# A change to a kernel

A Trainium2 kernel in raw Bass. Each change is traced through the code before it is run; then its result is given, and at the end why.

## The inputs

From the reference program:

~~~python
kernel_name = 'mk_flamingo_gated_d1_seqx_r8_3b777a'
~~~

The reference program's inputs, by name, type and shape:

~~~text
x: float32 [4, 256, 128]
ctx_2048: float32 [4, 256, 256]
mask_BxS2_fk1: float32 [4, 256]
g_xattn: float32 [1]
g_ffn: float32 [1]
L0_xattn_W_src: float32 [256, 256]
L0_xattn_b_src: float32 [256]
L0_xattn_W_tgt: float32 [128, 128]
L0_xattn_b_tgt: float32 [128]
L0_xattn_W_out: float32 [128, 256]
L0_xattn_b_out: float32 [128]
L0_ffn_router_w: float32 [128, 8]
L0_ffn_router_b: float32 [8]
L0_ffn_w1: float32 [8, 128, 1024]
L0_ffn_b1: float32 [8, 1024]
L0_ffn_w2: float32 [8, 512, 128]
L0_ffn_b2: float32 [8, 128]
~~~

## The kernel

This version passes the check below.

~~~python
import concourse.bass as bass
from concourse import mybir
from contextlib import ExitStack
B, S, D, F = 4, 256, 128, 256
H, HD = 8, 16
HP = 32
G, HG = 2, 4
P = 128
N = B * S
NT = N // P
E, HID = 8, 512
ROUTED = NT + E - 1
HC = HID // P
PAY = D + 1
EPS = 1e-5
MASKED = -2.0 ** 100
NOWHERE = 4 * N
A_WK, A_BQK, A_MASK, A_GATES, A_END = 0, 512, 516, 524, 526
B_ID, B_WQ, B_RW, B_RB, B_TRI, B_THR, B_PRI, B_ROW, B_TILE, B_TROW = 0, 128, 384, 392, 400, 528, 592, 600, 616, 736
B_END = 751
C_WV, C_WOX, C_WOA, C_BV, C_BO, C_END = 0, 256, 384, 512, 640, 768
assert B_TROW + ROUTED == B_END
def build(nc, x, ctxT, mask3, pack_a, pack_b, pack_c, w1, b1, w2, b2, out):
    f32, f32r, bf16, i32 = mybir.dt.float32, mybir.dt.float32r, mybir.dt.bfloat16, mybir.dt.int32
    ALU, ACT, AX = mybir.AluOpType, mybir.ActivationFunctionType, mybir.AxisListType
    ds = bass.ds
    slots = nc.dram_tensor("slots", (E * N + P, PAY), f32).ap()
    x1_dram = nc.dram_tensor("x1_dram", (N, D), f32).ap()
    with ExitStack() as ctx:
        def sb(name, shape, dt=f32):
            return ctx.enter_context(nc.sbuf_tensor(name, shape, dt))
        def sem(name):
            return ctx.enter_context(nc.semaphore(name))
        b_sb = sb("b_sb", [P, B_END])
        ident = b_sb[:, B_ID:B_ID + P]
        wq_sb = b_sb[:, B_WQ:B_WQ + G * P]
        rw_sb, rb_sb = b_sb[:, B_RW:B_RW + E], b_sb[:, B_RB:B_RB + E]
        c_sb = sb("c_sb", [P, C_END])
        wv_sb = c_sb[:, C_WV:C_WV + 2 * D].rearrange("p (f d) -> p f d", f=2)
        wox_sb, woa_sb = c_sb[:, C_WOX:C_WOX + D], c_sb[:, C_WOA:C_WOA + D]
        bv_sb, bo_sb = c_sb[:, C_BV:C_BV + D], c_sb[:, C_BO:C_BO + D]
        m_sb = sb("m_sb", [3, N + 2 * P + 2])
        mask3_sb, clear3_sb = m_sb[:, 0:N], m_sb[:, N + 2 * P:N + 2 * P + 2]
        sel3_sb = m_sb[:, N:N + 2 * P].rearrange("a (s p) -> a s p", s=2)
        maskcol_sb = sb("maskcol_sb", [P, NT])
        tg = sb("tg", [P, 2])
        warm = sb("warm", [1, 2])
        w1_sb = sb("w1_sb", [P, E * 2 * HID])
        w2_sb = sb("w2_sb", [P, E * HC * D])
        b2_sb = sb("b2_sb", [P, E * D])
        tri_bf = sb("tri_bf", [P, P], bf16)
        ones_bf = sb("ones_bf", [P, P], bf16)
        ones_f = sb("ones_f", [P, E])
        half_neg = sb("half_neg", [P, NT])
        stats = sb("stats", [P, NT, 6])
        mv = sb("mv", [P, NT, 2])
        veps = sb("veps", [P, NT])
        rstd = sb("rstd", [P, NT])
        stats2 = sb("stats2", [P, NT, 6])
        mv2 = sb("mv2", [P, NT, 2])
        veps2 = sb("veps2", [P, NT])
        rstd2 = sb("rstd2", [P, NT])
        xnT = sb("xnT", [P, N])
        k1 = sb("k1", [P, G, N])
        q1 = sb("q1", [P, G, N])
        k1r = sb("k1r", [P, G, N], f32r)
        q1r = sb("q1r", [P, G, N], f32r)
        vpad = sb("vpad", [P, NT, H, HP])
        negmax = sb("negmax", [P, 2, G, 2, P])
        q2 = sb("q2", [P, 2, G, S])
        x1 = sb("x1", [P, NT, D])
        qbd = sb("qbd", [P, 2, G, HG, S])
        probs = sb("probs", [P, G, 2, HG, S])
        o_sb = sb("o_sb", [P, G * S])
        rec = sb("rec", [P, 4, HG])
        attn = sb("attn", [P, 2, G, HG * HD])
        attnT = sb("attnT", [P, S])
        bot = sb("bot", [P, D])
        pay = sb("pay", [P, NT, PAY])
        xn2T = sb("xn2T", [P, S])
        xb = sb("xb", [P, NT, D])
        early = sb("early", [P, E * 2 * HID])
        b1_sb = early
        taken = [0]
        def carve(*shape):
            n = 1
            for d in shape:
                n *= d
            v = early[:, taken[0]:taken[0] + n]
            taken[0] += n
            return v.rearrange("p (a b) -> p a b", a=shape[0]) if len(shape) == 2 else v
        ctx_sb, maskkq, xn, x_sb = carve(2, N), carve(2, N), carve(NT, D), carve(NT, D)
        bmv, a_sb = carve(NT, D), carve(A_END)
        wk_sb = a_sb[:, A_WK:A_WK + 2 * G * P].rearrange("p (f o) -> p f o", f=2)
        bqk_sb = a_sb[:, A_BQK:A_BQK + 2 * G].rearrange("p (s g) -> p s g", s=2)
        assert taken[0] <= E * 2 * HID
        mask3b = probs[0:3, 0, 0, :, :].rearrange("p a b -> p (a b)")
        mask3t = q2[0:3, :, :, :].rearrange("p a b c -> p (a b c)")
        gsb, asb = k1[:, 0, :].rearrange("p (a b) -> p a b", a=2), k1[:, 1, :].rearrange("p (a b) -> p a b", a=2)
        sg, u = q1[:, 0, :].rearrange("p (a b) -> p a b", a=2), q1[:, 1, :].rearrange("p (a b) -> p a b", a=2)
        gT = xb[:, :, :].rearrange("p t d -> p (t d)").rearrange("p (a b) -> p a b", a=2)
        lg = sb("lg", [P, 2, E])
        lmax = sb("lmax", [P, 2])
        hit = sb("hit", [P, 2, E])
        key = sb("key", [P, 2, E])
        kmax = sb("kmax", [P, 2])
        onehot = sb("onehot", [P, NT, E], bf16)
        before = sb("before", [P, NT + 1, E], bf16)
        over = sb("over", [P, E, E])
        ntile = sb("ntile", [P, E])
        ends = sb("ends", [P, E])
        place = sb("place", [P, 2, E])
        placed = sb("placed", [P, 2, E])
        posf = sb("posf", [P, 2])
        pos = sb("pos", [P, NT], i32)
        past = sb("past", [P, ROUTED, E])
        npast = sb("npast", [P, ROUTED])
        expert = sb("expert", [P, ROUTED], i32)
        skip = sb("skip", [P, E])
        skipped = sb("skipped", [P, ROUTED, E])
        rowsum = sb("rowsum", [P, ROUTED])
        rowplus = sb("rowplus", [P, ROUTED])
        first_row = sb("first_row", [P, ROUTED], i32)
        fill = sb("fill", [P, PAY])
        xs = sb("xs", [P, 2, PAY])
        ids = sb("ids", [P, ROUTED], i32)
        x1g = sb("x1g", [P, 2, D])
        xT = sb("xT", [P, 2, P])
        yb = sb("yb", [P, 2, D])
        res = sb("res", [P, 2, D])
        bank = [ctx.enter_context(nc.psum_tensor(f"bank{i}", [P, 512], f32)) for i in range(8)]
        x_in, ctx_in, mask_in, a_in, b_in, c_in = map(sem, "x_in ctx_in mask_in a_in b_in c_in".split())
        w1_in, w2_in, b1_in = map(sem, "w1_in w2_in b1_in".split())
        pool_set, chain, pchain, achain = map(sem, "pool_set dve_step pool_step act_step".split())
        mask3_rdy, mask_ps, mask_rdy, var_rdy, rstd_rdy, xn_rdy = map(
            sem, "mask3_rdy mask_ps mask_rdy var_rdy rstd_rdy xn_rdy".split())
        xnT_ps, xnT_rdy, kq_ps, kq_rdy, kqr_rdy, v_ps, v_rdy, bmv_rdy, tg_rdy, xb_rdy = map(
            sem, "xnT_ps xnT_rdy kq_ps kq_rdy kqr_rdy v_ps v_rdy bmv_rdy tg_rdy xb_rdy".split())
        s1_ps, max_rdy, mt_ps, q2_rdy, qbd_rdy, s2_ps, exp_rdy, av_ps, o_rdy = map(
            sem, "s1_ps max_rdy mt_ps q2_rdy qbd_rdy s2_ps exp_rdy av_ps o_rdy".split())
        sum_ps, attn_rdy, proj_ps, var2_rdy, rstd2_rdy, xn2_rdy, xn2T_ps, xn2T_rdy, lg_ps, lg_rdy, hot_rdy = map(
            sem, "sum_ps attn_rdy proj_ps var2_rdy rstd2_rdy xn2_rdy xn2T_ps xn2T_rdy lg_ps lg_rdy hot_rdy".split())
        rank_ps, pos_rdy, expert_rdy, row_rdy, filled, id_rdy, sent, b2t_rdy, x1_rdy, x1_out, maskcol_rdy, col_rdy = map(
            sem, "rank_ps pos_rdy expert_rdy row_rdy filled id_rdy sent b2t_rdy x1_rdy x1_out maskcol_rdy col_rdy".split())
        oT_ps, norm_rdy, aT_ps = map(sem, "oT_ps norm_rdy aT_ps".split())
        ids_rdy, yb_rdy = sem("ids_rdy"), sem("yb_rdy")
        x1g_in = [sem("x1g_in0"), sem("x1g_in1")]
        xs_in = [sem("xs_in0"), sem("xs_in1")]
        out_done = [sem("out_done0"), sem("out_done1")]
        xT_ps, xT_rdy, hg_ps, ha_ps, g_rdy, a_rdy, sg_rdy, u_rdy, gT_ps, gT_rdy, y_ps, fin_rdy = map(
            sem, "xT_ps xT_rdy hg_ps ha_ps g_rdy a_rdy sg_rdy u_rdy gT_ps gT_rdy y_ps fin_rdy".split())
        block = ctx.enter_context(nc.Block())
        first_steps, loop_steps, last_steps = range(-2, 3), 5, range(13, ROUTED + 1)
        def steps(eng, step):
            for s in first_steps:
                step(s, s % 2, s // 2)
            with eng.Fori(0, loop_steps) as it:
                step(it * 2 + 3, 1, it + 1)
                step(it * 2 + 4, 0, it + 2)
            for s in last_steps:
                step(s, s % 2, s // 2)
        def is_tile(i):
            return not isinstance(i, int) or 0 <= i < ROUTED
        def is_first(i):
            return isinstance(i, int) and i == 0
        def later(i, lag):
            return not isinstance(i, int) or i >= lag
        @block.sync
        def _(sp):
            sp.dma_start(x_sb, x.rearrange("(t p) d -> p t d", p=P)).then_inc(x_in, 16)
            for half in range(2):
                cols = slice(half * 512, half * 512 + 512)
                sp.dma_start(ctx_sb[:, :, cols], ctxT.rearrange("(f p) t -> p f t", p=P)[:, :, cols]).then_inc(ctx_in, 16)
            sp.dma_start(c_sb[:, :], pack_c).then_inc(c_in, 16)
            sp.dma_start(w1_sb[:, :].rearrange("p (e f) -> p e f", e=E), w1.rearrange("e p f -> p e f")).then_inc(w1_in, 16)
            sp.dma_start(w2_sb[:, :].rearrange("p (e c d) -> p e c d", e=E, c=HC),
                         w2.rearrange("e (c p) d -> p e c d", p=P)).then_inc(w2_in, 16)
            sp.wait_ge(v_rdy, NT)
            sp.wait_ge(kq_rdy, 8)
            sp.wait_ge(xb_rdy, 1)
            sp.dma_start(b1_sb[:, :], b1.rearrange("e f -> (e f)").partition_broadcast(P)).then_inc(b1_in, 16)
            sp.dma_start(b2_sb[:, :], b2.rearrange("e f -> (e f)").partition_broadcast(P)).then_inc(b1_in, 16)
            for b in range(B):
                sp.wait_ge(x1_rdy, b + 1)
                sp.dma_start(x1_dram[b * S:(b + 1) * S, :].rearrange("(t p) d -> p t d", p=P),
                             x1[:, 2 * b:2 * b + 2, :]).then_inc(x1_out, 16)
            sp.wait_ge(row_rdy, 1)
            sp.wait_ge(sent, 16 * NT)
            def load(i, par):
                r = sp.value_load(first_row[0:1, ds(i, 1)], min_val=0, max_val=E * N)
                if later(i, 2):
                    sp.wait_ge(xT_ps, i - 1)
                    sp.wait_ge(ids_rdy, i - 1)
                sp.dma_start(xs[:, par, :], slots[ds(r, P), :]).then_inc(xs_in[par], 16)
            load(0, 0)
            load(1, 1)
            def step(s, par, half):
                if is_tile(s + 2) and later(s, 0):
                    load(s + 2, par)
            steps(sp, step)
            for par in range(2):
                sp.wait_ge(out_done[par], 16 * ((ROUTED + 1 - par) // 2))
        @block.gpsimd
        def _(pool):
            nc.gpsimd.memset(ones_bf[:, :], 1.0).then_inc(pool_set, 1)
            nc.gpsimd.memset(half_neg[:, :], -0.5).then_inc(pool_set, 1)
            nc.gpsimd.memset(fill[:, 0:D], 0.0).then_inc(pool_set, 1)
            nc.gpsimd.iota(fill[:, D:PAY].bitcast(i32), pattern=[[0, 1]], base=NOWHERE,
                           channel_multiplier=0).then_inc(pool_set, 1)
            nc.gpsimd.iota(pay[:, :, D:PAY].bitcast(i32), pattern=[[P, NT], [0, 1]], base=0,
                           channel_multiplier=1).then_inc(id_rdy, 1)
            def inverse_roots(n0, n1, var, tmp, root, ready, value, done):
                pool.wait_ge(ready, value)
                nc.gpsimd.tensor_scalar(tmp[:, n0:n1], var[:, n0:n1, 1], EPS, None, ALU.add).then_inc(pchain, 1)
                pchained[0] += 1
                pool.wait_ge(pchain, pchained[0])
                nc.gpsimd.tensor_tensor(root[:, n0:n1], tmp[:, n0:n1], half_neg[:, n0:n1], ALU.pow).then_inc(done, 1)
            pchained = [0]
            pool.wait_ge(pool_set, 4)
            inverse_roots(0, NT, mv, veps, rstd, var_rdy, 1, rstd_rdy)
            nc.gpsimd.memset(negmax[:, :, :, :, :], 0.0).then_inc(pool_set, 1)
            nc.gpsimd.memset(vpad[:, :, :, HD:HD + 1], 1.0).then_inc(pool_set, 1)
            nc.gpsimd.memset(vpad[:, :, :, HD + 1:HP], 0.0).then_inc(pool_set, 1)
            nc.gpsimd.memset(qbd[:, :, :, :, :], 0.0).then_inc(pool_set, 1)
            nc.gpsimd.memset(before[:, 0, :], 0.0).then_inc(pool_set, 1)
            nc.gpsimd.memset(ones_f[:, :], 1.0).then_inc(pool_set, 1)
            pool.wait_ge(a_in, 16)
            nc.gpsimd.tensor_copy(maskcol_sb[:, :], a_sb[:, A_MASK:A_MASK + NT]).then_inc(maskcol_rdy, 1)
            pool.wait_ge(c_in, 16)
            pool.wait_ge(maskcol_rdy, 1)
            nc.gpsimd.tensor_tensor(bmv, bv_sb.unsqueeze(1).broadcast_to([P, NT, D]),
                                    maskcol_sb[:, :].unsqueeze(2).broadcast_to([P, NT, D]), ALU.mult).then_inc(bmv_rdy, 1)
            pool.wait_ge(tg_rdy, 1)
            nc.gpsimd.tensor_scalar(bot[:, :], bo_sb, tg[:, 0:1], None, ALU.mult).then_inc(pchain, 1)
            pchained[0] += 1
            pool.wait_ge(pchain, pchained[0])
            pool.wait_ge(x_in, 16)
            nc.gpsimd.tensor_tensor(xb[:, :, :], x_sb, bot[:, :].unsqueeze(1).broadcast_to([P, NT, D]), ALU.add).then_inc(xb_rdy, 1)
            pool.dma_start(slots.rearrange("(i p) d -> p i d", p=P),
                           fill[:, :].unsqueeze(1).broadcast_to([P, E * N // P + 1, PAY])).then_inc(filled, 16)
            pool.wait_ge(b_in, 16)
            nc.gpsimd.tensor_copy(tri_bf[:, :], b_sb[:, B_TRI:B_TRI + P]).then_inc(pool_set, 1)
            for b in range(B):
                inverse_roots(2 * b, 2 * b + 2, mv2, veps2, rstd2, var2_rdy, b + 1, rstd2_rdy)
                if b == 0:
                    pool.wait_ge(b1_in, 32)
                    nc.gpsimd.tensor_scalar(b2_sb[:, :], b2_sb[:, :], tg[:, 1:2], None, ALU.mult).then_inc(b2t_rdy, 1)
                    pool.wait_ge(filled, 16)
                    pool.wait_ge(id_rdy, 1)
                pool.wait_ge(pos_rdy, b + 1)
                for t in range(2 * b, 2 * b + 2):
                    pool.indirect_dma_start(out=slots, out_offset=bass.IndirectOffsetOnAxis(ap=pos[:, t:t + 1], axis=0),
                                            in_=pay[:, t, :], in_offset=None).then_inc(sent, 16)
            nc.gpsimd.memset(x1g[:, :, :], 0.0).then_inc(pchain, 1)
            pool.wait_ge(pchain, pchained[0] + 1)
            pool.wait_ge(x1_out, 16 * B)
            def step(s, par, half):
                i = s + 1
                if is_tile(i):
                    pool.wait_ge(xs_in[1 - par], 16 * (i // 2 + 1))
                    nc.gpsimd.tensor_copy(ids[:, i:i + 1], xs[:, 1 - par, D:PAY].bitcast(i32)).then_inc(ids_rdy, 1)
                    pool.wait_ge(ids_rdy, i + 1)
                    if later(i, 2):
                        pool.wait_ge(fin_rdy, i - 1)
                    pool.indirect_dma_start(out=x1g[:, 1 - par, :], out_offset=None, in_=x1_dram,
                                            in_offset=bass.IndirectOffsetOnAxis(ap=ids[:, i:i + 1], axis=0),
                                            bounds_check=N - 1, oob_is_err=False).then_inc(x1g_in[1 - par], 16)
                i = s - 1
                if is_tile(i):
                    pool.wait_ge(fin_rdy, i + 1)
                    pool.indirect_dma_start(out=out, out_offset=bass.IndirectOffsetOnAxis(ap=ids[:, i:i + 1], axis=0),
                                            in_=res[:, 1 - par, :], in_offset=None, bounds_check=N - 1,
                                            oob_is_err=False).then_inc(out_done[1 - par], 16)
            for s in range(-2, ROUTED + 1):
                step(s, s % 2, s // 2)
        @block.scalar
        def _(act):
            act.dma_start(m_sb[:, :], mask3).then_inc(mask_in, 16)
            act.dma_start(a_sb, pack_a).then_inc(a_in, 16)
            act.dma_start(b_sb[:, :], pack_b).then_inc(b_in, 16)
            act.wait_ge(pool_set, 1)
            nc.scalar.activation(warm[:, 0:1], ones_bf[0:1, 0:1], ACT.Exp).then_inc(achain, 1)
            for side in range(2):
                act.wait_ge(mask_ps, side + 1)
                for half in range(2):
                    nc.scalar.activation(maskkq[:, side, half * 512:half * 512 + 512], bank[4 + 2 * side + half][:, :],
                                         ACT.Copy).then_inc(mask_rdy, 1)
            for half in range(2):
                act.wait_ge(xnT_ps, half + 1)
                nc.scalar.activation(xnT[:, half * 512:half * 512 + 512], bank[half][:, :], ACT.Copy).then_inc(xnT_rdy, 1)
            act.wait_ge(a_in, 16)
            nc.scalar.activation(tg[:, :], a_sb[:, A_GATES:A_GATES + 2], ACT.Tanh).then_inc(tg_rdy, 1)
            for n, (side, g, half) in enumerate(BLOCKS):
                src, dst = ((k1, k1r), (q1, q1r))[side]
                act.wait_ge(kq_rdy, n + 1)
                nc.scalar.activation(dst[:, g, half * 512:half * 512 + 512], src[:, g, half * 512:half * 512 + 512],
                                     ACT.Copy).then_inc(kqr_rdy, 1)
            act.wait_ge(pool_set, 10)
            def spread_queries(b):
                act.wait_ge(q2_rdy, b + 1)
                if b >= 2:
                    act.wait_ge(s2_ps, 8 * (b - 1))
                for j in range(HG):
                    nc.scalar.activation(qbd[HP * j:HP * (j + 1), b % 2, :, j, :], q2[HP * j:HP * (j + 1), b % 2, :, :],
                                         ACT.Copy).then_inc(qbd_rdy, 1)
            def exponentials(b, g):
                if b >= 1:
                    act.wait_ge(av_ps, 2 * (b - 1) + g + 1)
                for n in range(4):
                    st, hf = n // 2, n % 2
                    m = 8 * b + 4 * g + n
                    act.wait_ge(s2_ps, m + 1)
                    nc.scalar.activation(probs[:, g, st, 2 * hf:2 * hf + 2, :].rearrange("p j t -> p (j t)"),
                                         bank[4 + m % 2][:, :], ACT.Exp, scale=HD ** -0.5).then_inc(exp_rdy, 1)
            for b in range(B + 1):
                if b < B:
                    spread_queries(b)
                    exponentials(b, 0)
                if b >= 1:
                    act.wait_ge(aT_ps, b)
                    if b >= 2:
                        act.wait_ge(proj_ps, b - 1)
                    nc.scalar.activation(attnT[:, :], bank[7][:, 0:S], ACT.Copy).then_inc(attn_rdy, 1)
                if b < B:
                    exponentials(b, 1)
                    act.wait_ge(av_ps, 2 * b + 2)
                    if b >= 1:
                        act.wait_ge(oT_ps, b)
                    nc.scalar.activation(o_sb[:, :], bank[6][:, :], ACT.Copy).then_inc(o_rdy, 1)
                if b == B - 1:
                    nc.scalar.activation(warm[:, 1:2], ones_bf[0:1, 0:1], ACT.Sigmoid).then_inc(achain, 1)
                if b >= 1:
                    act.wait_ge(xn2T_ps, b)
                    nc.scalar.activation(xn2T[:, :], bank[7][:, 256:512], ACT.Copy).then_inc(xn2T_rdy, 1)
            def step(s, par, half):
                i = s + 1
                if is_tile(i):
                    act.wait_ge(g_rdy, i + 1)
                    if later(i, 2):
                        act.wait_ge(u_rdy, i - 1)
                    nc.scalar.activation(sg[:, 1 - par, :], gsb[:, 1 - par, :], ACT.Sigmoid).then_inc(sg_rdy, 1)
                i = s + 2
                if is_tile(i):
                    act.wait_ge(xT_ps, i + 1)
                    if later(i, 2):
                        act.wait_ge(ha_ps, i - 1)
                    nc.scalar.activation(xT[:, par, :], bank[4][:, 0:P], ACT.Copy).then_inc(xT_rdy, 1)
                i = s
                if is_tile(i):
                    act.wait_ge(gT_ps, i + 1)
                    if later(i, 2):
                        act.wait_ge(y_ps, i - 1)
                    nc.scalar.activation(gT[:, par, :], bank[5][:, :], ACT.Copy).then_inc(gT_rdy, 1)
            steps(act, step)
        @block.vector
        def _(dve):
            linked = [0]
            def link(ins):
                ins.then_inc(chain, 1)
                linked[0] += 1
                dve.wait_ge(chain, linked[0])
            dve.wait_ge(mask_in, 16)
            link(nc.vector.tensor_scalar(mask3t[:, :], mask3_sb[:, :], 0.0, clear3_sb[:, 0:1], ALU.is_equal, ALU.mult))
            nc.vector.scalar_tensor_tensor(mask3b[:, :], mask3_sb[:, :], clear3_sb[:, 1:2], mask3t[:, :],
                                           ALU.mult, ALU.add).then_inc(mask3_rdy, 1)
            dve.wait_ge(x_in, 16)
            for t in range(NT):
                last = nc.vector.bn_stats(stats[:, t, :], x_sb[:, t, :])
                if t < NT - 1:
                    last.then_inc(chain, 1)
                    linked[0] += 1
            link(last)
            for t in range(NT):
                last = nc.vector.bn_aggr(mv[:, t, :], stats[:, t, :])
            last.then_inc(var_rdy, 1)
            dve.wait_ge(var_rdy, 1)
            dve.wait_ge(rstd_rdy, 1)
            for t in range(NT):
                nc.vector.tensor_scalar(xn[:, t, :], x_sb[:, t, :], mv[:, t, 0:1], rstd[:, t:t + 1],
                                        ALU.subtract, ALU.mult).then_inc(xn_rdy, 1)
            def keys_queries(n):
                side, g, half = BLOCKS[n]
                cols = slice(half * 512, half * 512 + 512)
                dve.wait_ge(kq_ps, n + 1)
                nc.vector.scalar_tensor_tensor((k1, q1)[side][:, g, cols], bank[KQ_BANK[n]][:, :],
                                               bqk_sb[:, 1 - side, g:g + 1], maskkq[:, side, cols],
                                               ALU.add, ALU.mult).then_inc(kq_rdy, 1)
            def values():
                dve.wait_ge(bmv_rdy, 1)
                for t in range(NT):
                    dve.wait_ge(v_ps, t // 4 + 1)
                    nc.vector.scalar_tensor_tensor(vpad[:, t, :, 0:HD],
                                                   bank[V_BANK[t // 4]][:, t % 4 * D:t % 4 * D + D].rearrange("p (h d) -> p h d", h=H),
                                                   maskcol_sb[:, t:t + 1], bmv[:, t, :].rearrange("p (h d) -> p h d", h=H),
                                                   ALU.mult, ALU.add).then_inc(v_rdy, 1)
            def maxima(b, g):
                if b >= 2 and g == 0:
                    dve.wait_ge(mt_ps, b - 1)
                for j in range(HG):
                    dve.wait_ge(s1_ps, (2 * b + g) * HG + j + 1)
                    nc.vector.tensor_reduce(negmax[:, b % 2, g, :, HP * j + HD], bank[j][:, :].rearrange("p (t s) -> p t s", t=2),
                                            AX.X, ALU.max, negate=True).then_inc(max_rdy, 1)
            def normalise(b):
                dve.wait_ge(oT_ps, b + 1)
                o = bank[7][:, :].rearrange("p (n j c) -> p n j c", n=4, j=HG)
                link(nc.vector.reciprocal(rec[:, :, :], o[:, :, :, HD]))
                if b >= 1:
                    dve.wait_ge(aT_ps, b)
                for g in range(G):
                    nc.vector.tensor_tensor(attn[:, :, g, :].rearrange("p t (j d) -> p t j d", j=HG),
                                            o[:, 2 * g:2 * g + 2, :, 0:HD],
                                            rec[:, 2 * g:2 * g + 2, :].unsqueeze(3).broadcast_to([P, 2, HG, HD]),
                                            ALU.mult).then_inc(norm_rdy, 1)
            def residual(b):
                dve.wait_ge(proj_ps, b + 1)
                dve.wait_ge(xb_rdy, 1)
                nc.vector.scalar_tensor_tensor(x1[:, 2 * b:2 * b + 2, :],
                                               bank[7][:, 0:2 * D].rearrange("p (t d) -> p t d", t=2), tg[:, 0:1],
                                               xb[:, 2 * b:2 * b + 2, :], ALU.mult, ALU.add).then_inc(x1_rdy, 1)
                dve.wait_ge(x1_rdy, b + 1)
                nc.vector.bn_stats(stats2[:, 2 * b, :], x1[:, 2 * b, :]).then_inc(chain, 1)
                linked[0] += 1
                link(nc.vector.bn_stats(stats2[:, 2 * b + 1, :], x1[:, 2 * b + 1, :]))
                nc.vector.bn_aggr(mv2[:, 2 * b, :], stats2[:, 2 * b, :])
                nc.vector.bn_aggr(mv2[:, 2 * b + 1, :], stats2[:, 2 * b + 1, :]).then_inc(var2_rdy, 1)
            def second_norm(b):
                dve.wait_ge(var2_rdy, b + 1)
                dve.wait_ge(rstd2_rdy, b + 1)
                for t in range(2 * b, 2 * b + 2):
                    nc.vector.tensor_scalar(pay[:, t, 0:D], x1[:, t, :], mv2[:, t, 0:1], rstd2[:, t:t + 1],
                                            ALU.subtract, ALU.mult).then_inc(xn2_rdy, 1)
            def route(b):
                dve.wait_ge(lg_ps, b + 1)
                nc.vector.tensor_tensor(lg[:, :, :], bank[7][:, 0:2 * E].rearrange("p (t e) -> p t e", t=2),
                                        rb_sb[:, :].unsqueeze(1).broadcast_to([P, 2, E]), ALU.add).then_inc(lg_rdy, 1)
                dve.wait_ge(lg_rdy, b + 1)
                link(nc.vector.tensor_reduce(lmax[:, :], lg[:, :, :], AX.X, ALU.max))
                link(nc.vector.tensor_tensor(hit[:, :, :], lg[:, :, :], lmax[:, :].unsqueeze(2).broadcast_to([P, 2, E]), ALU.is_equal))
                link(nc.vector.tensor_tensor(key[:, :, :], hit[:, :, :],
                                             b_sb[:, B_PRI:B_PRI + E].unsqueeze(1).broadcast_to([P, 2, E]), ALU.mult))
                link(nc.vector.tensor_reduce(kmax[:, :], key[:, :, :], AX.X, ALU.max))
                nc.vector.tensor_tensor(onehot[:, 2 * b:2 * b + 2, :], key[:, :, :],
                                        kmax[:, :].unsqueeze(2).broadcast_to([P, 2, E]), ALU.is_equal).then_inc(hot_rdy, 1)
            def places(b):
                dve.wait_ge(hot_rdy, b + 1)
                for t in range(2 * b, 2 * b + 2):
                    nc.vector.tensor_tensor(before[:, t + 1, :], before[:, t, :], onehot[:, t, :], ALU.add).then_inc(col_rdy, 1)
                    dve.wait_ge(col_rdy, t + 1)
                dve.wait_ge(rank_ps, b + 1)
                link(nc.vector.tensor_tensor(place[:, :, :], bank[7][:, 32:32 + 2 * E].rearrange("p (t e) -> p t e", t=2),
                                             b_sb[:, B_ROW:B_ROW + 2 * E].rearrange("p (t e) -> p t e", t=2), ALU.add))
                link(nc.vector.tensor_tensor(placed[:, :, :], place[:, :, :], onehot[:, 2 * b:2 * b + 2, :], ALU.mult))
                link(nc.vector.tensor_reduce(posf[:, :], placed[:, :, :], AX.X, ALU.add))
                nc.vector.tensor_copy(pos[:, 2 * b:2 * b + 2], posf[:, :]).then_inc(pos_rdy, 1)
            dve.wait_ge(a_in, 16)
            dve.wait_ge(mask_rdy, 4)
            for n in range(6):
                keys_queries(n)
            dve.wait_ge(pool_set, 10)
            maxima(0, 0)
            keys_queries(6)
            keys_queries(7)
            maxima(0, 1)
            values()
            maxima(1, 0)
            maxima(1, 1)
            dve.wait_ge(b_in, 16)
            for b in range(B + 1):
                if b < B:
                    dve.wait_ge(mt_ps, b + 1)
                    if b >= 2:
                        dve.wait_ge(qbd_rdy, HG * (b - 1))
                    nc.vector.tensor_tensor(q2[:, b % 2, :, :], q1[:, :, b * S:(b + 1) * S],
                                            bank[7][:, :].rearrange("p (g t) -> p g t", g=G), ALU.add).then_inc(q2_rdy, 1)
                if b >= 1:
                    normalise(b - 1)
                    residual(b - 1)
                if b + 2 < B:
                    maxima(b + 2, 0)
                if b >= 1:
                    second_norm(b - 1)
                if b + 2 < B:
                    maxima(b + 2, 1)
                if b >= 1:
                    route(b - 1)
                    places(b - 1)
            total = bank[0][:, 0:E]
            link(nc.vector.tensor_tensor(over[:, :, :], total.unsqueeze(2).broadcast_to([P, E, E]),
                                         b_sb[:, B_THR:B_THR + E * E].rearrange("p (e k) -> p e k", e=E), ALU.is_gt))
            link(nc.vector.tensor_reduce(ntile[:, :], over[:, :, :], AX.X, ALU.add))
            nc.vector.tensor_scalar(skip[:, :], ntile[:, :], -float(P), float(N), ALU.mult, ALU.add).then_inc(chain, 1)
            linked[0] += 1
            link(nc.vector.tensor_tensor_scan(ends[:, :], ones_f[:, :], ntile[:, :], 0.0, ALU.mult, ALU.add))
            link(nc.vector.tensor_tensor(past[:, :, :], ends[:, :].unsqueeze(1).broadcast_to([P, ROUTED, E]),
                                         b_sb[:, B_TILE:B_TROW].rearrange("p (i e) -> p i e", i=ROUTED), ALU.is_le))
            link(nc.vector.tensor_tensor(skipped[:, :, :], past[:, :, :], skip[:, :].unsqueeze(1).broadcast_to([P, ROUTED, E]),
                                         ALU.mult))
            link(nc.vector.tensor_reduce(rowsum[:, :], skipped[:, :, :], AX.X, ALU.add))
            link(nc.vector.tensor_tensor(rowplus[:, :], rowsum[:, :], b_sb[:, B_TROW:B_END], ALU.add))
            nc.vector.tensor_scalar(first_row[:, :], rowplus[:, :], float(E * N), None, ALU.min).then_inc(row_rdy, 1)
            link(nc.vector.tensor_reduce(npast[:, :], past[:, :, :], AX.X, ALU.add))
            nc.vector.tensor_scalar(expert[:, :], npast[:, :], float(E - 1), None, ALU.min).then_inc(expert_rdy, 1)
            dve.wait_ge(expert_rdy, 1)
            dve.wait_ge(b2t_rdy, 1)
            def step(s, par, half):
                i = s + 1
                if is_tile(i):
                    if is_first(i):
                        dve.wait_ge(b1_in, 32)
                    e = dve.value_load(expert[0:1, ds(i, 1)], min_val=0, max_val=E - 1)
                    dve.wait_ge(hg_ps, i + 1)
                    nc.vector.tensor_tensor(gsb[:, 1 - par, :], bank[4 - 2 * par - 2][:, :],
                                            b1_sb[:, ds(e * (2 * HID) + HID, HID)], ALU.add).then_inc(g_rdy, 1)
                    dve.wait_ge(ha_ps, i + 1)
                    nc.vector.tensor_tensor(asb[:, 1 - par, :], bank[4 - 2 * par - 1][:, :],
                                            b1_sb[:, ds(e * (2 * HID), HID)], ALU.add).then_inc(a_rdy, 1)
                    dve.wait_ge(a_rdy, i + 1)
                    dve.wait_ge(sg_rdy, i + 1)
                    if later(i, 2):
                        dve.wait_ge(gT_ps, i - 1)
                    nc.vector.tensor_tensor(u[:, 1 - par, :], asb[:, 1 - par, :], sg[:, 1 - par, :], ALU.mult).then_inc(u_rdy, 1)
                i = s - 1
                if is_tile(i):
                    e = dve.value_load(expert[0:1, ds(i, 1)], min_val=0, max_val=E - 1)
                    dve.wait_ge(y_ps, i + 1)
                    nc.vector.scalar_tensor_tensor(yb[:, 1 - par, :], bank[6 + 1 - par][:, 0:D], tg[:, 1:2],
                                                   b2_sb[:, ds(e * D, D)], ALU.mult, ALU.add).then_inc(yb_rdy, 1)
                    pair = i // 2 if isinstance(i, int) else half - (1 - par)
                    dve.wait_ge(x1g_in[1 - par], 16 * (pair + 1))
                    if later(i, 2):
                        dve.wait_ge(out_done[1 - par], 16 * pair)
                    dve.wait_ge(yb_rdy, i + 1)
                    nc.vector.tensor_tensor(res[:, 1 - par, :], yb[:, 1 - par, :], x1g[:, 1 - par, :],
                                            ALU.add).then_inc(fin_rdy, 1)
            steps(dve, step)
        @block.tensor
        def _(pe):
            pe.wait_ge(pool_set, 1)
            for n in range(24):
                nc.tensor.matmul(bank[0][:, 0:P], ones_bf[:, :], ones_bf[:, :], start=True, stop=True)
            pe.wait_ge(mask3_rdy, 1)
            for side in range(2):
                for half in range(2):
                    mm = nc.tensor.matmul(bank[4 + 2 * side + half][:, :], sel3_sb[:, side, :],
                                          mask3b[:, half * 512:half * 512 + 512], start=True, stop=True)
                mm.then_inc(mask_ps, 1)
            def project(n):
                side, g, half = BLOCKS[n]
                cols = slice(half * 512, half * 512 + 512)
                if side == 0:
                    for f in range(2):
                        mm = nc.tensor.matmul(bank[KQ_BANK[n]][:, :], wk_sb[:, f, g * P:(g + 1) * P], ctx_sb[:, f, cols],
                                              start=f == 0, stop=f == 1)
                else:
                    mm = nc.tensor.matmul(bank[KQ_BANK[n]][:, :], wq_sb[:, g * P:(g + 1) * P], xnT[:, cols], start=True, stop=True)
                mm.then_inc(kq_ps, 1)
            pe.wait_ge(a_in, 16)
            pe.wait_ge(ctx_in, 32)
            project(0)
            project(1)
            pe.wait_ge(mask_rdy, 4)
            project(2)
            project(3)
            pe.wait_ge(b_in, 16)
            for t in range(NT):
                pe.wait_ge(xn_rdy, t + 1)
                mm = nc.tensor.transpose(bank[t // 4][:, t % 4 * P:t % 4 * P + P], xn[:, t, :], ident)
                if t % 4 == 3:
                    mm.then_inc(xnT_ps, 1)
            pe.wait_ge(xnT_rdy, 1)
            project(4)
            project(5)
            pe.wait_ge(xnT_rdy, 2)
            pe.wait_ge(kq_rdy, 4)
            project(6)
            project(7)
            def project_values():
                pe.wait_ge(c_in, 16)
                pe.wait_ge(kq_rdy, 6)
                for t in range(NT):
                    for f in range(2):
                        mm = nc.tensor.matmul(bank[V_BANK[t // 4]][:, t % 4 * D:t % 4 * D + D], ctx_sb[:, f, t * P:(t + 1) * P],
                                              wv_sb[:, f, :], start=f == 0, stop=f == 1)
                    if t % 4 == 3:
                        mm.then_inc(v_ps, 1)
            def scores_for_max(b, groups=range(G)):
                for g in groups:
                    n = 2 * b + g
                    for tt in range(2):
                        for j in range(HG):
                            if tt == 0 and n >= 1:
                                pe.wait_ge(max_rdy, (n - 1) * HG + j + 1)
                            q0 = b * S + tt * P
                            mm = nc.tensor.matmul(bank[j][:, tt * S:(tt + 1) * S], q1r[HP * j:HP * (j + 1), g, q0:q0 + P],
                                                  k1r[HP * j:HP * (j + 1), g, b * S:(b + 1) * S], start=True, stop=True)
                            if tt == 1:
                                mm.then_inc(s1_ps, 1)
            def transpose_max(b):
                pe.wait_ge(max_rdy, 2 * HG * (b + 1))
                if b >= 2:
                    pe.wait_ge(pos_rdy, b - 1)
                for g in range(G):
                    for tt in range(2):
                        c = (2 * g + tt) * P
                        mm = nc.tensor.transpose(bank[7][:, c:c + P], negmax[:, b % 2, g, tt, :], ident)
                mm.then_inc(mt_ps, 1)
            def scores(b, g):
                pe.wait_ge(qbd_rdy, HG * (b + 1))
                for n in range(4):
                    st, hf = n // 2, n % 2
                    m = 8 * b + 4 * g + n
                    if m >= 2:
                        pe.wait_ge(exp_rdy, m - 1)
                    k0 = b * S + st * P
                    nc.tensor.matmul(bank[4 + m % 2][:, :], k1[:, g, k0:k0 + P],
                                     qbd[:, b % 2, g, 2 * hf:2 * hf + 2, :].rearrange("p j t -> p (j t)"),
                                     start=True, stop=True).then_inc(s2_ps, 1)
            def values(b, g):
                if g == 0 and b >= 1:
                    pe.wait_ge(o_rdy, b)
                for st in range(2):
                    pe.wait_ge(exp_rdy, 8 * b + 4 * g + 2 * st + 2)
                    for j in range(HG):
                        mm = nc.tensor.matmul(bank[6][HP * j:HP * (j + 1), g * S:(g + 1) * S], vpad[:, 2 * b + st, HG * g + j, :],
                                              probs[:, g, st, j, :], start=st == 0, stop=st == 1)
                mm.then_inc(av_ps, 1)
            def transpose_output(b):
                pe.wait_ge(o_rdy, b + 1)
                for n in range(4):
                    mm = nc.tensor.transpose(bank[7][:, n * P:(n + 1) * P], o_sb[:, n * P:(n + 1) * P], ident)
                mm.then_inc(oT_ps, 1)
            def transpose_attention(b):
                pe.wait_ge(norm_rdy, 2 * (b + 1))
                for tt in range(2):
                    mm = nc.tensor.transpose(bank[7][:, tt * P:(tt + 1) * P], attn[:, tt, :, :].rearrange("p g c -> p (g c)"), ident)
                mm.then_inc(aT_ps, 1)
            def output_projection(b):
                pe.wait_ge(attn_rdy, b + 1)
                for tt in range(2):
                    t0 = b * S + tt * P
                    o = bank[7][:, tt * D:(tt + 1) * D]
                    nc.tensor.matmul(o, xnT[:, t0:t0 + P], wox_sb, start=True, stop=False)
                    mm = nc.tensor.matmul(o, attnT[:, tt * P:(tt + 1) * P], woa_sb, start=False, stop=True)
                mm.then_inc(proj_ps, 1)
            def transpose_norm(b):
                pe.wait_ge(xn2_rdy, 2 * (b + 1))
                for tt in range(2):
                    mm = nc.tensor.transpose(bank[7][:, 256 + tt * P:256 + tt * P + P], pay[:, 2 * b + tt, 0:D], ident)
                mm.then_inc(xn2T_ps, 1)
            def router(b):
                pe.wait_ge(xn2T_rdy, b + 1)
                for tt in range(2):
                    mm = nc.tensor.matmul(bank[7][:, tt * E:(tt + 1) * E], xn2T[:, tt * P:(tt + 1) * P], rw_sb,
                                          start=True, stop=True)
                mm.then_inc(lg_ps, 1)
            def ranks(b):
                pe.wait_ge(hot_rdy, b + 1)
                pe.wait_ge(pool_set, 11)
                r = bank[7][:, 32:32 + 2 * E].rearrange("p (t e) -> p t e", t=2)
                nc.tensor.matmul(r, tri_bf[:, :], onehot[:, 2 * b:2 * b + 2, :], start=True, stop=False)
                pe.wait_ge(col_rdy, 2 * b + 1)
                mm = nc.tensor.matmul(r, ones_bf[:, :], before[:, 2 * b:2 * b + 2, :], start=False, stop=True)
                if b == B - 1:
                    pe.wait_ge(col_rdy, NT)
                    mm = nc.tensor.matmul(bank[0][:, 0:E], ones_bf[:, :], before[:, NT, :], start=True, stop=True)
                mm.then_inc(rank_ps, 1)
            pe.wait_ge(kqr_rdy, 6)
            scores_for_max(0, [0])
            project_values()
            scores_for_max(0, [1])
            scores_for_max(1)
            pe.wait_ge(kqr_rdy, 8)
            pe.wait_ge(v_rdy, NT)
            for b in range(B + 1):
                if b < B:
                    transpose_max(b)
                    scores(b, 0)
                if b >= 1:
                    pe.wait_ge(q2_rdy, min(b + 1, B))
                    if b == B:
                        pe.wait_ge(pos_rdy, B - 1)
                    transpose_output(b - 1)
                if b < B:
                    values(b, 0)
                if b >= 1:
                    transpose_attention(b - 1)
                if b < B:
                    scores(b, 1)
                if b >= 1:
                    output_projection(b - 1)
                if b < B:
                    values(b, 1)
                if b + 2 < B:
                    scores_for_max(b + 2, [0])
                if b >= 1:
                    transpose_norm(b - 1)
                if b + 2 < B:
                    scores_for_max(b + 2, [1])
                if b >= 1:
                    router(b - 1)
                    ranks(b - 1)
            def step(s, par, half):
                i = s + 1
                if is_tile(i):
                    if is_first(i):
                        pe.wait_ge(w1_in, 16)
                        pe.wait_ge(expert_rdy, 1)
                    e = pe.value_load(expert[0:1, ds(i, 1)], min_val=0, max_val=E - 1)
                    pe.wait_ge(xT_rdy, i + 1)
                    if later(i, 2):
                        pe.wait_ge(a_rdy, i - 1)
                    nc.tensor.matmul(bank[2 * (1 - par)][:, :], xT[:, 1 - par, :], w1_sb[:, ds(e * (2 * HID) + HID, HID)],
                                     start=True, stop=True).then_inc(hg_ps, 1)
                    nc.tensor.matmul(bank[2 * (1 - par) + 1][:, :], xT[:, 1 - par, :], w1_sb[:, ds(e * (2 * HID), HID)],
                                     start=True, stop=True).then_inc(ha_ps, 1)
                i = s + 2
                if is_tile(i):
                    pe.wait_ge(xs_in[par], 16 * (half + 2))
                    if later(i, 1):
                        pe.wait_ge(xT_rdy, i)
                    nc.tensor.transpose(bank[4][:, 0:P], xs[:, par, 0:D], ident).then_inc(xT_ps, 1)
                i = s
                if is_tile(i):
                    pe.wait_ge(u_rdy, i + 1)
                    if later(i, 1):
                        pe.wait_ge(gT_rdy, i)
                    for c in range(HC):
                        mm = nc.tensor.transpose(bank[5][:, c * P:(c + 1) * P], u[:, par, c * P:(c + 1) * P], ident)
                    mm.then_inc(gT_ps, 1)
                i = s - 1
                if is_tile(i):
                    if is_first(i):
                        pe.wait_ge(w2_in, 16)
                    e = pe.value_load(expert[0:1, ds(i, 1)], min_val=0, max_val=E - 1)
                    pe.wait_ge(gT_rdy, i + 1)
                    if later(i, 2):
                        pe.wait_ge(fin_rdy, i - 1)
                    for c in range(HC):
                        mm = nc.tensor.matmul(bank[6 + 1 - par][:, 0:D], gT[:, 1 - par, c * P:(c + 1) * P],
                                              w2_sb[:, ds(e * (HC * D) + c * D, D)], start=c == 0, stop=c == HC - 1)
                    mm.then_inc(y_ps, 1)
            steps(pe, step)
BLOCKS = [(0, 0, 0), (0, 1, 0), (0, 0, 1), (0, 1, 1), (1, 0, 0), (1, 1, 0), (1, 0, 1), (1, 1, 1)]
KQ_BANK = [2, 3, 4, 5, 6, 7, 4, 5]
V_BANK = [6, 7]
def pad_heads(a):
    import numpy as np
    a = a.reshape(a.shape[:-1] + (H, HD))
    return np.concatenate([a, np.zeros(a.shape[:-1] + (HP - HD,), a.dtype)], -1).reshape(a.shape[:-2] + (H * HP,))
def shape_constants():
    import numpy as np
    f = np.float32
    c = np.zeros((P, B_END - B_TRI), f)
    o = -B_TRI
    c[:, o + B_TRI:o + B_TRI + P] = np.triu(np.ones((P, P), f), 1)
    c[:, o + B_THR:o + B_THR + E * E] = np.tile(np.arange(E) * P, E)
    c[:, o + B_PRI:o + B_PRI + E] = E - np.arange(E)
    c[:, o + B_ROW:o + B_ROW + 2 * E] = np.tile(np.arange(E) * N, 2)
    c[:, o + B_TILE:o + B_TROW] = np.repeat(np.arange(ROUTED), E)
    c[:, o + B_TROW:o + B_END] = np.arange(ROUTED) * P
    row = np.arange(P) % HP
    sel3 = np.zeros((3, 2, P), f)
    sel3[0, :, row < HD] = 1
    sel3[2, 0, row == HD] = 1
    sel3[1, 0, row == HD + 1] = 1
    sel3[2, 1, row == HD + 1] = 1
    clear3 = np.array([[0, 1], [MASKED, 0], [0, 1]], f)
    return c, np.concatenate([sel3.reshape(3, 2 * P), clear3], 1)
def kernel(x, ctx_2048, mask_BxS2_fk1, g_xattn, g_ffn, L0_xattn_W_src, L0_xattn_b_src, L0_xattn_W_tgt, L0_xattn_b_tgt,
           L0_xattn_W_out, L0_xattn_b_out, L0_ffn_router_w, L0_ffn_router_b, L0_ffn_w1, L0_ffn_b1, L0_ffn_w2, L0_ffn_b2):
    import numpy as np
    import concourse.bacc as bacc
    from concourse.bass_utils import run_bass_kernel_spmd as run
    a = np.asarray
    consts, sel3 = shape_constants()
    mask = a(mask_BxS2_fk1).reshape(1, N)
    w_src, b_src, w_out = a(L0_xattn_W_src), a(L0_xattn_b_src), a(L0_xattn_W_out)
    row = np.arange(P) % HP
    bq = pad_heads(a(L0_xattn_b_tgt)).reshape(G, P).T.copy()
    bk = pad_heads(b_src[:D]).reshape(G, P).T.copy()
    bq[row == HD + 1] = 1
    bk[(row == HD) | (row == HD + 1)] = 1
    def by_rows(m):
        return m.reshape(-1, P, m.shape[1]).transpose(1, 0, 2).reshape(P, -1)
    def on_all(v):
        return np.broadcast_to(v, (P, v.size))
    arrays = {
        "x": a(x).reshape(N, D),
        "ctxT": a(ctx_2048).reshape(N, F).T,
        "mask3": np.concatenate([np.concatenate([mask, mask, np.ones_like(mask)]), sel3], 1),
        "pack_a": np.concatenate([by_rows(pad_heads(w_src[:D].T)), bq, bk, mask.reshape(NT, P).T,
                                  on_all(a(g_xattn)), on_all(a(g_ffn))], 1),
        "pack_b": np.concatenate([np.eye(P, dtype=np.float32), pad_heads(a(L0_xattn_W_tgt).T), a(L0_ffn_router_w),
                                  on_all(a(L0_ffn_router_b)), consts], 1),
        "pack_c": np.concatenate([by_rows(w_src[D:].T), w_out[:, :D].T, w_out[:, D:].T, on_all(b_src[D:]),
                                  on_all(a(L0_xattn_b_out))], 1),
        "w1": a(L0_ffn_w1), "b1": a(L0_ffn_b1), "w2": a(L0_ffn_w2), "b2": a(L0_ffn_b2),
    }
    nc = bacc.Bacc("TRN2", target_bir_lowering=False, num_devices=1)
    arrays = {f"in_{k}": np.ascontiguousarray(v) for k, v in arrays.items()}
    args = [nc.dram_tensor(k, v.shape, mybir.dt.from_np(v.dtype), kind="ExternalInput").ap() for k, v in arrays.items()]
    out = nc.dram_tensor("out_0", (N, D), mybir.dt.float32, kind="ExternalOutput").ap()
    build(nc, *args, out)
    r = run(nc, [arrays], core_ids=[0])
    return np.asarray(r.results[0]["out_0"]).reshape(B, S, D)
~~~

## The check

Each version is built for the chip and then run in the instruction-level simulator with its race detector on. The run must end, and the outputs must be finite and agree with the reference within bounds. A version can fail by a data race, a semaphore race, a deadlock, NaN or inf, wrong values, a read of memory that it has not written, or a refusal by the build. The simulator fills memory that was never written with NaN and refuses most reads of bytes that still belong to an earlier tile.

## Change 1, to the kernel above

~~~diff
--- before.py
+++ after.py
@@ -143,7 +143,7 @@
         rank_ps, pos_rdy, expert_rdy, row_rdy, filled, id_rdy, sent, b2t_rdy, x1_rdy, x1_out, maskcol_rdy, col_rdy = map(
             sem, "rank_ps pos_rdy expert_rdy row_rdy filled id_rdy sent b2t_rdy x1_rdy x1_out maskcol_rdy col_rdy".split())
         oT_ps, norm_rdy, aT_ps = map(sem, "oT_ps norm_rdy aT_ps".split())
-        ids_rdy, yb_rdy = sem("ids_rdy"), sem("yb_rdy")
+        ids_rdy, yb_rdy, x1g_clear = map(sem, "ids_rdy yb_rdy x1g_clear".split())
         x1g_in = [sem("x1g_in0"), sem("x1g_in1")]
         xs_in = [sem("xs_in0"), sem("xs_in1")]
         out_done = [sem("out_done0"), sem("out_done1")]
@@ -222,6 +222,7 @@
             nc.gpsimd.memset(vpad[:, :, :, HD:HD + 1], 1.0).then_inc(pool_set, 1)
             nc.gpsimd.memset(vpad[:, :, :, HD + 1:HP], 0.0).then_inc(pool_set, 1)
             nc.gpsimd.memset(qbd[:, :, :, :, :], 0.0).then_inc(pool_set, 1)
+            nc.gpsimd.memset(x1g[:, :, :], 0.0).then_inc(x1g_clear, 1)
             nc.gpsimd.memset(before[:, 0, :], 0.0).then_inc(pool_set, 1)
             nc.gpsimd.memset(ones_f[:, :], 1.0).then_inc(pool_set, 1)
             pool.wait_ge(a_in, 16)
@@ -251,28 +252,23 @@
                 for t in range(2 * b, 2 * b + 2):
                     pool.indirect_dma_start(out=slots, out_offset=bass.IndirectOffsetOnAxis(ap=pos[:, t:t + 1], axis=0),
                                             in_=pay[:, t, :], in_offset=None).then_inc(sent, 16)
-            nc.gpsimd.memset(x1g[:, :, :], 0.0).then_inc(pchain, 1)
-            pool.wait_ge(pchain, pchained[0] + 1)
             pool.wait_ge(x1_out, 16 * B)
-            def step(s, par, half):
-                i = s + 1
-                if is_tile(i):
-                    pool.wait_ge(xs_in[1 - par], 16 * (i // 2 + 1))
-                    nc.gpsimd.tensor_copy(ids[:, i:i + 1], xs[:, 1 - par, D:PAY].bitcast(i32)).then_inc(ids_rdy, 1)
-                    pool.wait_ge(ids_rdy, i + 1)
-                    if later(i, 2):
-                        pool.wait_ge(fin_rdy, i - 1)
-                    pool.indirect_dma_start(out=x1g[:, 1 - par, :], out_offset=None, in_=x1_dram,
-                                            in_offset=bass.IndirectOffsetOnAxis(ap=ids[:, i:i + 1], axis=0),
-                                            bounds_check=N - 1, oob_is_err=False).then_inc(x1g_in[1 - par], 16)
+            pool.wait_ge(x1g_clear, 1)
+            def step(s):
                 i = s - 1
                 if is_tile(i):
                     pool.wait_ge(fin_rdy, i + 1)
                     pool.indirect_dma_start(out=out, out_offset=bass.IndirectOffsetOnAxis(ap=ids[:, i:i + 1], axis=0),
-                                            in_=res[:, 1 - par, :], in_offset=None, bounds_check=N - 1,
-                                            oob_is_err=False).then_inc(out_done[1 - par], 16)
+                                            in_=res[:, i % 2, :], in_offset=None, bounds_check=N - 1,
+                                            oob_is_err=False).then_inc(out_done[i % 2], 16)
+                i = s + 1
+                if is_tile(i):
+                    pool.wait_ge(ids_rdy, i + 1)
+                    pool.indirect_dma_start(out=x1g[:, i % 2, :], out_offset=None, in_=x1_dram,
+                                            in_offset=bass.IndirectOffsetOnAxis(ap=ids[:, i:i + 1], axis=0),
+                                            bounds_check=N - 1, oob_is_err=False).then_inc(x1g_in[i % 2], 16)
             for s in range(-2, ROUTED + 1):
-                step(s, s % 2, s // 2)
+                step(s)
         @block.scalar
         def _(act):
             act.dma_start(m_sb[:, :], mask3).then_inc(mask_in, 16)
@@ -503,6 +499,10 @@
             dve.wait_ge(expert_rdy, 1)
             dve.wait_ge(b2t_rdy, 1)
             def step(s, par, half):
+                i = s + 2
+                if is_tile(i):
+                    dve.wait_ge(xs_in[par], 16 * (half + 2))
+                    nc.vector.tensor_copy(ids[:, ds(i, 1)], xs[:, par, D:PAY].bitcast(i32)).then_inc(ids_rdy, 1)
                 i = s + 1
                 if is_tile(i):
                     if is_first(i):
~~~

### Trace

1. The hunks, in order.
 - Semaphores: `ids_rdy, yb_rdy` now come from a `map` that also makes `x1g_clear`, one more semaphore.
 - Pool setup: `memset(x1g)` moves between the `qbd` and `before` memsets and increments `x1g_clear`.
 - Pool tail: the old memset and its `pchain` wait go, and `pool.wait_ge(x1g_clear, 1)` follows the `x1_out` wait. The Pool step loses its `xs_in` wait, its `ids` copy and its explicit `fin_rdy, i - 1` wait. The scatter of tile s-1 now precedes the gather of tile s+1.
 - DVE step: a new first part for tile s+2 waits on `xs_in[par]`, copies the id column into `ids[:, ds(i, 1)]` and increments `ids_rdy`.

2. Setup counts. Does the moved memset disturb `pool_set`? The first four increments make 4. Then `negmax`, two `vpad`, `qbd`, `before` and `ones_f` make 10, and `tri_bf` makes 11. The x1g memset uses its own semaphore, so the waits for 10 and 11 keep their meaning. `pchain` is waited at `pchained[0]` values only, and the removed increment came after all of them. The names bind in order: the map string is "ids_rdy yb_rdy x1g_clear". The printed names stay below the 256 semaphores on the core, of which some are reserved.

3. Early clearing of x1g. Could another tensor share its bytes? `x1g = sb("x1g", [P, 2, D])` is its own allocation, not a carve of `early`, `probs` or `q2`. Its only other writer is the gather, which Pool issues after `pool.wait_ge(x1g_clear, 1)`. Rows with id 4096 exceed `bounds_check=N - 1` (1023) and are left alone, so they hold zeros or an older finite row. Every gather comes after the clear, and DVE reads only after `x1g_in`. The bytes are initialised.

4. Values of the new DVE wait. PE already waits `xs_in[par], 16 * (half + 2)` for tile s+2.
 - s=-2: par 0, half -1, value 16, tile 0.
 - s=-1: par 1, half -1, value 16, tile 1.
 - s=0: par 0, half 0, value 32, tile 2, the second load of parity 0.
 - s=3 (it=0): par 1, half 1, value 48, tile 5, the third load after tiles 1 and 3.
 - s=12 (it=4): par 0, half 6, value 128, tile 14, the eighth even load.
 - s=13: tile 15 is refused by `is_tile`, as ROUTED is 15.
 Each tile from 0 to 14 is copied once, and `ids_rdy` reaches 15. The index in the loop is at most 14, inside the 15 columns.

5. Legality and exactness of the copy. Input `xs[:, par, D:PAY].bitcast(i32)` and output `ids[:, ds(i, 1)]` are both [P, 1] int32 in SBUF, both starting at partition 0. At worst VectorE converts these integers through fp32, which the Trainium skill's VectorE page calls exact only below 2^24. The ids are 0 to 1023 or 4096, so all are exact. The column offset is a loop expression. The same `ds(i, 1)` form indexes `expert` on this engine, and register-held offsets already select `b1_sb`. The offset is a whole element, so alignment holds. A single SBUF input gives no quadrant mismatch.

6. Can `xs` be overwritten under the new reader? SP's `load(i)` waits `xT_ps, i - 1` and `ids_rdy, i - 1`. For tile 2 this is `ids_rdy >= 1`, tile 0 copied. For tile 14 it is 13, tile 12 copied. The copy's increment is attached to the DVE instruction, whose queue the skill states is strict FIFO, and DVE is now the only incrementer. The same chain guards the semaphore: the next increment of `xs_in[par]` cannot begin before DVE has passed its wait for the previous load, nor before PE has, through `xT_ps`. No DMA of another tile can fill the count.

7. Can Pool use `ids` early? The gather of tile i waits `ids_rdy, i + 1`. The scatter of the same tile comes two Pool steps later, in the same sequencer, so its index column is complete too. Does a later DVE copy race with a descriptor generator reading an earlier column? The columns are separate 4-byte words and none is rewritten. The two accesses touch different bytes at run time.

8. The lost explicit `fin_rdy, i - 1`. At Pool s=1, tile 0 is scattered after `fin_rdy >= 1`, then tile 2 is gathered into x1g[0]. The old wait was also for 1. At s=13, tile 12 waits for 13 and then tile 14 is gathered, whose old wait was 13. At s=-1 and s=0, tiles 0 and 1 have no predecessor. Thus scatter-before-gather supplies exactly the removed wait. `fin_rdy` is incremented by the `res` add that reads x1g, after DVE waited for `x1g_in`, so both WAR and DMA WAW are covered, and `x1g_in[par]` never has two gathers in flight.

9. Parity and output slots. The old `1 - par` for i=s±1 equals `i % 2`: s=1 gives 0 for tiles 0 and 2. DVE waits `out_done[...] >= 16 * pair` before rewriting `res`. For tile 2, pair is 1, one completed even scatter. The scatter of tile 2 cannot be issued until `fin_rdy >= 3`, hence after that wait. SP's final waits are 16·8 for parity 0 and 16·7 for parity 1, which match 8 even and 7 odd tiles.

10. Could the new DVE wait close a cycle? At the start, DVE step -2 needs load 0, which needs `row_rdy` (issued before on DVE) and `sent` 128. The sends need `pos_rdy`, also earlier on DVE, and `b2t_rdy` was already passed. `load(1)` has no later condition. At DVE step 0, load 2 needs tile 0 transposed and copied: PE step -2 and DVE step -2.
 In the middle, at DVE step s=5, tile 7 needs `xT_ps >= 6` and `ids_rdy >= 6`. The sixth transpose, of tile 5, is in PE step 3. It follows the w1 matmuls of tile 4, which need `xT_rdy >= 5` and `a_rdy >= 3`, and it needs `xT_rdy >= 5`. Before it, PE step 2 finishes tile 1's second matmul and tile 2's transposes, needing `u_rdy >= 3` from DVE step 1. ACT step 2 supplies the xT copy of tile 4 after the sigmoid of tile 3, whose `g_rdy` is from DVE step 2. All of these are before DVE step 5, so load 7 can arrive.

11. The swapped Pool order against DVE. DVE step s=5 finishes tile 4 and waits for its gather, in Pool step 3. Before that gather Pool waits `fin_rdy >= 3`, tile 2, finished in DVE step 3. It also waits `ids_rdy >= 5`, tile 4, copied in DVE step 2. The `out_done` needed for tile 4 covers tiles 0 and 2, scattered by Pool step 3. No wait points forward. At the end, DVE step 15 finishes tile 14, gathered in Pool step 13 after `fin_rdy >= 13` from DVE step 13. Pool step 15 scatters it.

12. Weighing. No fault was met. The riskiest new access is the DVE read of `xs` against SP's refill, closed by `sp.wait_ge(ids_rdy, i - 1)`. Next is the gather into x1g without its own wait, closed by the preceding `pool.wait_ge(fin_rdy, i + 1)` of tile i-2. The residual doubt is how the build handles the loop-indexed write to `ids`. The forecast is a pass.

Verdict before the run: it passes the check (chance of passing: 90 in 100).

### Result

The version passed the check.

## Why change 1 passed

A near version failed with a semaphore race:

~~~text
SemaphoreRace: DVE (I-1101) waits for semaphore $167 x1g_in0 >= 16, which can be met by Pool (I-292) (incremented it to 16) and also by Pool (I-300) (incremented it to 32): on hardware the wait may pass after either.
~~~

From that version to this one (the hunks that bear on the fault; 5 others are left out):

~~~diff
--- before.py
+++ after.py
@@ -258,10 +256,4 @@
             pool.wait_ge(x1g_clear, 1)
             def step(s):
-                i = s + 2
-                if is_tile(i):
-                    pool.wait_ge(ids_rdy, i + 1)
-                    pool.indirect_dma_start(out=x1g[:, i * D:(i + 1) * D], out_offset=None, in_=x1_dram,
-                                            in_offset=bass.IndirectOffsetOnAxis(ap=ids[:, i:i + 1], axis=0),
-                                            bounds_check=N - 1, oob_is_err=False).then_inc(x1g_in[i % 2], 16)
                 i = s - 1
                 if is_tile(i):
@@ -270,4 +262,10 @@
                                             in_=res[:, i % 2, :], in_offset=None, bounds_check=N - 1,
                                             oob_is_err=False).then_inc(out_done[i % 2], 16)
+                i = s + 1
+                if is_tile(i):
+                    pool.wait_ge(ids_rdy, i + 1)
+                    pool.indirect_dma_start(out=x1g[:, i % 2, :], out_offset=None, in_=x1_dram,
+                                            in_offset=bass.IndirectOffsetOnAxis(ap=ids[:, i:i + 1], axis=0),
+                                            bounds_check=N - 1, oob_is_err=False).then_inc(x1g_in[i % 2], 16)
             for s in range(-2, ROUTED + 1):
                 step(s)
~~~

The easiest place to break is the gather into `x1g[:, i % 2, :]`. Change 1 removes its own `pool.wait_ge(fin_rdy, i - 1)`. Tiles 0 and 2 share `x1g_in0`, and DVE waits on it with `16 * (pair + 1)`, which is 16 for tile 0.

What keeps it right is that the scatter part now comes first in the Pool step. At s=1 Pool passes `pool.wait_ge(fin_rdy, i + 1)` for tile 0, value 1, and only then gathers tile 2. `fin_rdy` is incremented by the `res` add, which comes after DVE's `x1g_in` wait and reads the slot. That one wait therefore protects both the count and the buffer.

The near version gathered `i = s + 2` ahead of the scatter. At s=-2 and s=0 it issued tiles 0 and 2 with no `fin_rdy` wait between them. Its message says the wait for 16 can be met by I-292 (16) and also by I-300 (32); these are likely those two gathers. Its 15 separate x1g slots removed the overwrite, but the two parity semaphores still mixed. The rule comes from the message. The Trainium skill's DMA page agrees: two DMAs in flight on one semaphore can fill each other's count.

The new DVE reader of `xs` is held by SP's `sp.wait_ge(ids_rdy, i - 1)`.

The trace in hindsight. The forecast was right. Step 8 decided it: at Pool s=1, `fin_rdy >= 1` stands before the gather of tile 2, and at s=13 the value is 13 before tile 14, so `x1g_in[par]` has one gather in flight. Step 12 ranked the `xs` refill as the riskiest access and this gather second; the near run shows that the gather's order is what an adjacent design got wrong. The pass settles step 12's open doubt that the build might refuse the loop-indexed write to `ids`, and agrees with steps 10 and 11 that no wait cycle exists. It settles nothing about a chip.

To carry over. When a gather loses its own wait or moves earlier in a pipelined loop, check that the consumer's wait for the previous DMA on the same parity semaphore has passed, or that the increments it counts have all arrived, before the next is issued; a separate buffer per tile does not replace that.
